# Causal attention with relative bias, then gated feed-forward, both layer-normalised

A Trainium2 kernel in Tile, and a series of changes to it. Each change is traced through the code, then its result is given.

The kernel walks 64 units (8 batches by 8 head pairs), each with eight 128-row score blocks taken in the order `ORDER`, so its main loop has 512 steps plus two to empty the pipeline. TensorE makes projections, scores and outputs in PSUM; VectorE adds bias, finds maxima and transposes 32 by 32 blocks; ScalarE does exponentials and PSUM copies; GpSimd normalises; sync DMAs load rows and the attention weights and move the transposed blocks across partitions. Between attention steps the loop pops stages from three Python lists: `out_q` (output projection and first residual), `ffn_q` (feed-forward) and `in_q` (the next batch's normalised input). Tiles share slots by tag, for example one slot for each of `y0` to `y3` and two for `ao`, and the dependencies and slot releases tracked for those tiles order the engines, and the body enters `tc.manual_schedule()`, which by its name keeps code order.

## The reference

~~~python
import numpy as np
import jax
import jax.numpy as jnp
def _softmax(x, axis=-1):
    return jax.nn.softmax(x, axis=axis)
def _gelu(x):
    return jax.nn.gelu(x, approximate=True)
def _silu(x):
    return jax.nn.silu(x)
def _sigmoid(x):
    return jax.nn.sigmoid(x)
def _layernorm(x, axis=-1, eps=1e-05):
    m = jnp.mean(x, axis=axis, keepdims=True)
    v = jnp.var(x, axis=axis, keepdims=True)
    return (x - m) / jnp.sqrt(v + eps)
def _scatter_add(tgt, idx, src, axis=0):
    return tgt.at[idx].add(src)
def _segment_sum(src, seg, n):
    return jax.ops.segment_sum(src, seg, n)
kernel_name = 'mk_sandwich_d1_jaxref_r4_41892a'
def setup_inputs(seed: int=0):
    np.random.seed(seed)
    _w = jnp.asarray
    def _L0_attn_setup():
        import jax, jax.numpy as jnp
        import numpy as np
        B, T, C = (4, 512, 256)
        H, D = (16, 64)
        MAX_REL = 16
        NUM_BUCKETS = 2 * MAX_REL + 1
        key = jax.random.key(seed)
        ks = jax.random.split(key, 7)
        x = jax.random.normal(ks[0], (B, T, C), dtype=jnp.float32)
        Wq = jax.random.normal(ks[1], (H, C, D), dtype=jnp.float32) * 0.02
        Wk = jax.random.normal(ks[2], (H, C, D), dtype=jnp.float32) * 0.02
        Wv = jax.random.normal(ks[3], (H, C, D), dtype=jnp.float32) * 0.02
        Wp = jax.random.normal(ks[4], (H * D, C), dtype=jnp.float32) * 0.02
        bp = jnp.zeros((C,), dtype=jnp.float32)
        rel_table = jax.random.normal(ks[5], (NUM_BUCKETS, H), dtype=jnp.float32) * 0.02
        return {'x': x, 'Wq': Wq, 'Wk': Wk, 'Wv': Wv, 'Wp': Wp, 'bp': bp, 'rel_table': rel_table}
    _L0_attn_in = _L0_attn_setup()
    def _L0_ffn_setup():
        import jax, jax.numpy as jnp
        import numpy as np
        DIM = 256
        def _reference_tuple_inner(x, W_r, W_k, W_v, mu_r, mu_k):
            B, T, C = x.shape
            x_prev = jnp.concatenate([jnp.zeros((B, 1, C), x.dtype), x[:, :-1, :]], axis=1)
            xr = mu_r * x + (1.0 - mu_r) * x_prev
            xk = mu_k * x + (1.0 - mu_k) * x_prev
            r = jax.nn.sigmoid(jnp.einsum('btc,dc->btd', xr, W_r))
            k = jnp.einsum('btc,dc->btd', xk, W_k)
            k_act = jnp.square(jax.nn.relu(k))
            out = r * jnp.einsum('btc,dc->btd', k_act, W_v)
            new_state = x[:, -1, :]
            return (out, new_state)
        key = jax.random.key(seed)
        ks = jax.random.split(key, 6)
        B, T, C = (8, 512, DIM)
        x = jax.random.normal(ks[0], (B, T, C), dtype=jnp.float32)
        s = 1.0 / np.sqrt(C)
        W_r = jax.random.uniform(ks[1], (C, C), jnp.float32, -s, s)
        W_k = jax.random.uniform(ks[2], (C, C), jnp.float32, -s, s)
        W_v = jax.random.uniform(ks[3], (C, C), jnp.float32, -s, s)
        mu_r = jax.random.uniform(ks[4], (C,), jnp.float32)
        mu_k = jax.random.uniform(ks[5], (C,), jnp.float32)
        return {'x': x, 'W_r': W_r, 'W_k': W_k, 'W_v': W_v, 'mu_r': mu_r, 'mu_k': mu_k}
    _L0_ffn_in = _L0_ffn_setup()
    _d = {'L0_attn_x': _L0_attn_in['x'], 'L0_attn_Wq': _L0_attn_in['Wq'], 'L0_attn_Wk': _L0_attn_in['Wk'], 'L0_attn_Wv': _L0_attn_in['Wv'], 'L0_attn_Wp': _L0_attn_in['Wp'], 'L0_attn_bp': _L0_attn_in['bp'], 'L0_attn_rel_table': _L0_attn_in['rel_table'], 'L0_ffn_W_r': _L0_ffn_in['W_r'], 'L0_ffn_W_k': _L0_ffn_in['W_k'], 'L0_ffn_W_v': _L0_ffn_in['W_v'], 'L0_ffn_mu_r': _L0_ffn_in['mu_r'], 'L0_ffn_mu_k': _L0_ffn_in['mu_k']}
    _x0 = _d['L0_attn_x']
    _d['L0_attn_x'] = jax.random.normal(jax.random.fold_in(jax.random.key(seed), 1), (8, 1024, 256), dtype=_x0.dtype)
    del _x0
    return _d
def reference(L0_attn_x, L0_attn_Wq, L0_attn_Wk, L0_attn_Wv, L0_attn_Wp, L0_attn_bp, L0_attn_rel_table, L0_ffn_W_r, L0_ffn_W_k, L0_ffn_W_v, L0_ffn_mu_r, L0_ffn_mu_k):
    def _L0_attn_ref(x, Wq, Wk, Wv, Wp, bp, rel_table):
        import jax, jax.numpy as jnp
        import numpy as np
        B, T, C = (4, 512, 256)
        H, D = (16, 64)
        MAX_REL = 16
        NUM_BUCKETS = 2 * MAX_REL + 1
        Tq = x.shape[1]
        pos = jnp.arange(Tq)
        rel = pos[None, :] - pos[:, None]
        idx = jnp.clip(rel + MAX_REL, 0, NUM_BUCKETS - 1)
        bias = rel_table[idx]
        bias = jnp.transpose(bias, (2, 0, 1))
        q = jnp.einsum('btc,hcd->bhtd', x, Wq)
        k = jnp.einsum('btc,hcd->bhtd', x, Wk)
        v = jnp.einsum('btc,hcd->bhtd', x, Wv)
        scale = 1.0 / jnp.sqrt(jnp.float32(D))
        scores = jnp.einsum('bhtd,bhsd->bhts', q, k) * scale + bias[None]
        causal = jnp.tril(jnp.ones((Tq, Tq), dtype=bool))
        scores = jnp.where(causal[None, None], scores, jnp.float32(-jnp.inf))
        w = jax.nn.softmax(scores, axis=-1)
        out = jnp.einsum('bhts,bhsd->bhtd', w, v)
        out = jnp.transpose(out, (0, 2, 1, 3)).reshape(x.shape[0], Tq, H * D)
        return out @ Wp + bp
    def _L0_ffn_ref(x, W_r, W_k, W_v, mu_r, mu_k):
        import jax, jax.numpy as jnp
        import numpy as np
        DIM = 256
        def _reference_tuple_inner(x, W_r, W_k, W_v, mu_r, mu_k):
            B, T, C = x.shape
            x_prev = jnp.concatenate([jnp.zeros((B, 1, C), x.dtype), x[:, :-1, :]], axis=1)
            xr = mu_r * x + (1.0 - mu_r) * x_prev
            xk = mu_k * x + (1.0 - mu_k) * x_prev
            r = jax.nn.sigmoid(jnp.einsum('btc,dc->btd', xr, W_r))
            k = jnp.einsum('btc,dc->btd', xk, W_k)
            k_act = jnp.square(jax.nn.relu(k))
            out = r * jnp.einsum('btc,dc->btd', k_act, W_v)
            new_state = x[:, -1, :]
            return (out, new_state)
        return _reference_tuple_inner(x, W_r, W_k, W_v, mu_r, mu_k)[0]
    x = L0_attn_x
    x = x + _layernorm(_L0_attn_ref(_layernorm(x, axis=-1), L0_attn_Wq, L0_attn_Wk, L0_attn_Wv, L0_attn_Wp, L0_attn_bp, L0_attn_rel_table), axis=-1)
    x = x + _layernorm(_L0_ffn_ref(_layernorm(x, axis=-1), L0_ffn_W_r, L0_ffn_W_k, L0_ffn_W_v, L0_ffn_mu_r, L0_ffn_mu_k), axis=-1)
    return x
_drawn_inputs = setup_inputs
def setup_inputs(seed=0):
    import zlib
    import numpy as np
    out = dict(_drawn_inputs(seed))
    spreads = {'L0_attn_bp': (0.0, 0.1)}
    factors = {'L0_attn_Wq': 3.981, 'L0_attn_Wk': 3.997, 'L0_attn_rel_table': 24.807}
    for name, (base, spread) in spreads.items():
        noise = np.random.default_rng([zlib.crc32(name.encode()), seed]).standard_normal(out[name].shape)
        drawn = base * np.exp(spread * noise) if base else spread * noise
        out[name] = jnp.asarray(drawn.astype(out[name].dtype))
    for name, factor in factors.items():
        out[name] = (out[name] * factor).astype(out[name].dtype)
    return out
~~~

## The kernel

This version passes the check below.

~~~python
from contextlib import ExitStack
import concourse.bass as bass
import concourse.tile as tile
from concourse import mybir
from concourse.masks import make_identity
from concourse._compat import with_exitstack
F32 = mybir.dt.float32
AF = mybir.ActivationFunctionType
ALU = mybir.AluOpType
AX = mybir.AxisListType
PSUM = bass.MemoryType.PSUM
EPS = 1e-5
MAX_REL = 16
MASKED = -1e30
ORDER = (7, 1, 6, 0, 5, 3, 4, 2)
@with_exitstack
def tile_attn_ffn_block(
    ctx: ExitStack,
    tc: tile.TileContext,
    x: bass.AP,
    Wq: bass.AP,
    Wk: bass.AP,
    Wv: bass.AP,
    Wp: bass.AP,
    bp: bass.AP,
    rel_table: bass.AP,
    W_r: bass.AP,
    W_k: bass.AP,
    W_v: bass.AP,
    mu_r: bass.AP,
    mu_k: bass.AP,
    out: bass.AP,
):
    nc = tc.nc
    B, T, C = x.shape
    H, _, D = Wq.shape
    P = 128
    NT = T // P
    NC = C // P
    NPAIR = H // 2
    NCP = NT // 2
    CT = 2 * P
    HB = 512
    BW = P + MAX_REL
    WL = P - 1 + BW
    QD = 32
    NQ = P // QD
    QSCALE = D**-0.5
    assert (NT, NC) == (8, 2)
    const = ctx.enter_context(tc.tile_pool(name="const", bufs=1))
    ctx.enter_context(tc.manual_schedule())
    ident = const.tile([P, P], F32, name="ident")
    make_identity(nc, ident)
    wp_sb = const.tile([P, NPAIR, C], F32, name="wp_sb")
    wrT = const.tile([P, NC, C], F32, name="wrT")
    wkT = const.tile([P, NC, C], F32, name="wkT")
    wvT = const.tile([P, NC, C], F32, name="wvT")
    bp_bc = const.tile([P, C], F32, name="bp_bc")
    mu = const.tile([P, 2, NC], F32, name="mu")
    onem = const.tile([P, 2, NC], F32, name="onem")
    bm = const.tile([P, H, BW], F32, name="bm")
    mhalf = const.tile([P, 2], F32, name="mhalf")
    nc.gpsimd.memset(mhalf, -0.5)
    dram = ctx.enter_context(tc.tile_pool(name="dram", bufs=1, space=bass.MemoryType.DRAM))
    ps_l = ctx.enter_context(tc.tile_pool(name="ps_l", bufs=1, space=PSUM))
    ps_h = ctx.enter_context(tc.tile_pool(name="ps_h", bufs=1, space=PSUM))
    ps_m = ctx.enter_context(tc.tile_pool(name="ps_m", bufs=2, space=PSUM))
    small = ctx.enter_context(tc.tile_pool(name="small", bufs=4))
    ins = ctx.enter_context(tc.tile_pool(name="ins", bufs=2))
    acts = ctx.enter_context(tc.tile_pool(name="acts", bufs=2))
    def pm_tile(name):
        return ps_m.tile([P, HB], F32, tag="pm", name=name)
    def load_rows(b, c, what):
        t = ins.tile(
            [P, 2, C], F32, tag=what, name=f"{what}_{b}_{c}", bufs=2 if what == "xin" else 1
        )
        nc.sync.dma_start(
            t, x[b, c * CT : (c + 1) * CT, :].rearrange("(n p) c -> p n c", p=P)
        )
        return t
    def load_weights(pr):
        res = []
        for name, w in (("wq", Wq), ("wk", Wk), ("wv", Wv)):
            t = ins.tile([P, NC, P], F32, tag=name, name=f"{name}_{pr}")
            for cc in range(NC):
                nc.sync.dma_start(
                    t[:, cc, :].rearrange("p (h d) -> p h d", d=D),
                    w[2 * pr : 2 * pr + 2, cc * P : (cc + 1) * P, :].rearrange("h p d -> p h d"),
                )
            res.append(t)
        return res
    def norm_stats(src, what):
        st = small.tile([P, 2, 6], F32, tag="st", name=f"st_{what}")
        mv = small.tile([P, 2, 2], F32, tag="mv", name=f"mv_{what}")
        for i in range(2):
            nc.vector.bn_stats(st[:, i, :], src[:, i, :])
            nc.vector.bn_aggr(mv[:, i, :], st[:, i, :])
        ve = small.tile([P, 2], F32, tag="ve", name=f"ve_{what}")
        nc.vector.tensor_scalar(ve, mv[:, :, 1], EPS, None, ALU.add)
        rs = small.tile([P, 2], F32, tag="rs", name=f"rs_{what}")
        nc.gpsimd.tensor_tensor(rs, ve, mhalf, ALU.pow)
        nb = small.tile([P, 2], F32, tag="nb", name=f"nb_{what}")
        nc.vector.scalar_tensor_tensor(nb, mv[:, :, 0], -1.0, rs, ALU.mult, ALU.mult)
        return rs, nb
    def normed(dst, src, rn):
        rs, nb = rn
        for i in range(2):
            nc.gpsimd.tensor_scalar(
                dst[:, i, :], src[:, i, :], rs[:, i : i + 1], nb[:, i : i + 1], ALU.mult, ALU.add
            )
    def turned(dst, src, what):
        pm = pm_tile(f"pm_t_{what}")
        pmv = pm.rearrange("p (c t) -> p c t", c=NC)
        for k in range(2):
            for cc in range(NC):
                nc.tensor.transpose(
                    pmv[:, cc, k * P : (k + 1) * P], src[:, k, cc * P : (cc + 1) * P], ident
                )
        nc.scalar.copy(dst, pmv)
    first_rows = [load_rows(0, c, "xin") for c in range(2)]
    first_w = load_weights(0)
    with tc.tile_pool(name="prep", bufs=1) as prep:
        tab = prep.tile([P, MAX_REL + 1, H], F32, name="tab")
        nc.scalar.dma_start(
            tab.rearrange("p k h -> p (k h)"),
            rel_table[0 : MAX_REL + 1, :].rearrange("k h -> (k h)").partition_broadcast(P),
        )
        raws = []
        for src in (W_r, W_k, W_v):
            raw = prep.tile([P, NC, C], F32, tag="raw", name="raw", bufs=3)
            nc.scalar.dma_start(raw, src.rearrange("(k p) c -> p k c", p=P))
            raws.append(raw)
        nc.scalar.dma_start(bp_bc, bp.partition_broadcast(P))
        for i, m in enumerate((mu_r, mu_k)):
            nc.scalar.dma_start(mu[:, i, :], m.rearrange("(k p) -> p k", p=P))
        line = prep.tile([P, H, WL], F32, name="line")
        nc.gpsimd.memset(line[:, :, 0:P], 0.0)
        nc.gpsimd.memset(line[:, :, P + MAX_REL : WL], MASKED)
        nc.vector.tensor_tensor(
            line[:, :, P : P + MAX_REL],
            tab[:, 1 : MAX_REL + 1, :].rearrange("p k h -> p h k"),
            tab[:, 0:1, :].rearrange("p k h -> p h k").to_broadcast([P, H, MAX_REL]),
            ALU.subtract,
        )
        skew = dram.tile([P, H * WL], F32, name="skew")
        nc.sync.dma_start(skew, line.rearrange("p h w -> p (h w)"))
        moved = bass.AP(
            tensor=skew.tensor,
            offset=skew.offset + P - 1,
            ap=[[H * WL - 1, P], [WL, H], [1, BW]],
        )
        nc.sync.dma_start(bm, moved)
        nc.vector.tensor_scalar(onem, mu, -1.0, 1.0, ALU.mult, ALU.add)
        for raw, dst, scale in zip(raws, (wrT, wkT, wvT), (1.0, 1.0, 0.5)):
            pm = pm_tile("pm_w")
            pmv = pm.rearrange("p (c t) -> p c t", c=NC)
            for cc in range(NC):
                for dd in range(NC):
                    nc.tensor.transpose(
                        pmv[:, cc, dd * P : (dd + 1) * P], raw[:, dd, cc * P : (cc + 1) * P], ident
                    )
            nc.scalar.mul(dst, pmv, scale)
    nc.sync.dma_start(wp_sb, Wp.rearrange("(k p) c -> p k c", p=P))
    turnp = ctx.enter_context(tc.tile_pool(name="turnp", bufs=1))
    turn_l = turnp.tile([P, NT, NQ, 2, 2, QD], F32, name="turn_l")
    nc.vector.memset(turn_l[:, NT - 1, :, 0, :, :], 0.0)
    turn_h = turnp.tile([P, NT // 2, NQ, 2, 2, QD], F32, name="turn_h")
    nc.vector.memset(turn_h[:, 1, :, 0, :, :], 0.0)
    nc.vector.memset(turn_h[:, 3, :, 0, :, :], 0.0)
    def stages_in(b, halves):
        for c in range(NCP):
            box = {}
            def s0(c=c, box=box):
                box["x"] = first_rows[c] if b == 0 and c < 2 else load_rows(b, c, "xin")
            def s1(c=c, box=box):
                box["rn"] = norm_stats(box["x"], f"in_{b}_{c}")
            def s2(c=c, box=box):
                xn = acts.tile([P, 2, C], F32, tag="xn", name=f"xn_in_{b}_{c}")
                normed(xn, box["x"], box["rn"])
                box["xn"] = xn
            def s3(c=c, box=box):
                if c % 2 == 0:
                    halves.append(
                        acts.tile([P, NC, HB], F32, tag=f"xnT{c // 2}", name=f"xnT_{b}_{c // 2}")
                    )
                o = (c % 2) * CT
                turned(halves[c // 2][:, :, o : o + CT], box["xn"], f"in_{b}_{c}")
            yield from (s0, s1, s2, s3)
    def stages_out(b, c, oT, ys):
        box = {}
        def s0():
            box["x"] = load_rows(b, c, "xre")
            box["ao"] = acts.tile([P, 2, C], F32, tag="ao", name=f"ao_{b}_{c}")
        def mm(k):
            def go():
                pm = pm_tile(f"pm_p_{b}_{c}_{k}")
                for pr in range(NPAIR):
                    nc.tensor.matmul(
                        pm[:, :C],
                        oT[pr, c][:, k * P : (k + 1) * P],
                        wp_sb[:, pr, :],
                        start=(pr == 0),
                        stop=(pr == NPAIR - 1),
                    )
                nc.vector.tensor_tensor(box["ao"][:, k, :], pm[:, :C], bp_bc, ALU.add)
            return go
        def s3():
            box["rn"] = norm_stats(box["ao"], f"ao_{b}_{c}")
        def s4():
            y = acts.tile([P, 2, C], F32, tag=f"y{c}", name=f"y_{b}_{c}", bufs=1)
            normed(y, box["ao"], box["rn"])
            nc.gpsimd.tensor_tensor(y, y, box["x"], ALU.add)
            ys[c] = y
        return [s0, mm(0), mm(1), s3, s4]
    def stages_ffn(b, c, ys, carry):
        box = {}
        def s0():
            box["rn"] = norm_stats(ys[c], f"y_{b}_{c}")
        def s1():
            box["yn"] = acts.tile([P, 2, C], F32, tag="xn", name=f"yn_{b}_{c}")
            normed(box["yn"], ys[c], box["rn"])
        def s2():
            ynT = acts.tile([P, NC, CT + 1], F32, tag="ynT", name=f"ynT_{b}_{c}", bufs=1)
            if c == 0:
                nc.gpsimd.memset(ynT[:, :, 0], 0.0)
            else:
                nc.gpsimd.tensor_copy(ynT[:, :, 0], carry[0])
            turned(ynT[:, :, 1 : CT + 1], box["yn"], f"y_{b}_{c}")
            if c + 1 < NCP:
                carry[:] = [small.tile([P, NC], F32, tag="carry", name=f"carry_{b}_{c}")]
                nc.gpsimd.tensor_copy(carry[0], ynT[:, :, CT])
            box["ynT"] = ynT
        def mix(w, name):
            def go():
                ynT = box["ynT"]
                t = acts.tile([P, NC, CT], F32, tag=name, name=f"{name}_{b}_{c}", bufs=1)
                for cc in range(NC):
                    nc.scalar.mul(t[:, cc, :], ynT[:, cc, 0:CT], onem[:, w, cc : cc + 1])
                    nc.vector.scalar_tensor_tensor(
                        t[:, cc, :],
                        ynT[:, cc, 1 : CT + 1],
                        mu[:, w, cc : cc + 1],
                        t[:, cc, :],
                        ALU.mult,
                        ALU.add,
                    )
                box[name] = t
            return go
        def keys():
            pm = pm_tile(f"pm_k_{b}_{c}")
            pmv = pm.rearrange("p (k f) -> p k f", k=2)
            for dd in range(NC):
                for cc in range(NC):
                    nc.tensor.matmul(
                        pmv[:, dd, :],
                        wkT[:, cc, dd * P : (dd + 1) * P],
                        box["xk"][:, cc, :],
                        start=(cc == 0),
                        stop=(cc == NC - 1),
                    )
            ka = acts.tile([P, NC, CT], F32, tag="ka", name=f"ka_{b}_{c}", bufs=1)
            nc.scalar.activation(ka, pmv, AF.Relu)
            nc.gpsimd.tensor_tensor(ka, ka, ka, ALU.mult)
            box["ka"] = ka
        def second(lhs, w, what):
            pm = pm_tile(f"pm_{what}_{b}_{c}")
            pmv = pm.rearrange("p (k f) -> p k f", k=2)
            for kk in range(2):
                for cc in range(NC):
                    nc.tensor.matmul(
                        pmv[:, kk, :],
                        lhs[:, cc, kk * P : (kk + 1) * P],
                        w[:, cc, :],
                        start=(cc == 0),
                        stop=(cc == NC - 1),
                    )
            return pmv
        def gate():
            r = acts.tile([P, 2, C], F32, tag="r", name=f"r_{b}_{c}", bufs=1)
            nc.scalar.activation(r, second(box["xr"], wrT, "r"), AF.Tanh, scale=0.5)
            box["r"] = r
        def values():
            f = acts.tile([P, 2, C], F32, tag="ao", name=f"f_{b}_{c}")
            nc.vector.scalar_tensor_tensor(
                f, box["r"], 1.0, second(box["ka"], wvT, "v"), ALU.add, ALU.mult
            )
            box["f"] = f
        def s8():
            box["rn2"] = norm_stats(box["f"], f"f_{b}_{c}")
        def s9():
            f = box["f"]
            normed(f, f, box["rn2"])
            nc.gpsimd.tensor_tensor(f, f, ys[c], ALU.add)
            nc.sync.dma_start(
                out[b, c * CT : (c + 1) * CT, :].rearrange("(n p) c -> p n c", p=P), f
            )
        return [s0, s1, s2, mix(1, "xk"), mix(0, "xr"), keys, gate, values, s8, s9]
    def project(b, pr, name, w, g, half, dst, scale):
        pm = pm_tile(f"pm_{name}_{b}_{pr}_{g}")
        for cc in range(NC):
            nc.tensor.matmul(
                pm, w[:, cc, :], half[:, cc, :], start=(cc == 0), stop=(cc == NC - 1)
            )
        nc.scalar.mul(dst[:, g * HB : (g + 1) * HB], pm, scale)
    def project_v(b, pr, w, g, half, v):
        pm = pm_tile(f"pm_v_{b}_{pr}_{g}")
        pmv = pm.rearrange("p (k f) -> p k f", f=P)
        for k in range(NT // 2):
            for cc in range(NC):
                nc.tensor.matmul(
                    pmv[:, k, :],
                    half[:, cc, k * P : (k + 1) * P],
                    w[:, cc, :],
                    start=(cc == 0),
                    stop=(cc == NC - 1),
                )
        nc.scalar.copy(v[:, g * NT // 2 : (g + 1) * NT // 2, :], pmv)
    def scores(st, tb):
        n = (tb + 1) * P
        pool, size, tag = (ps_l, T, "sl") if n > HB else (ps_h, HB, "sh")
        s = pool.tile([P, 2, size], F32, tag=tag, name=f"s_{st['what']}_{tb}")
        for c0 in range(0, n, HB):
            c1 = min(n, c0 + HB)
            for hh in range(2):
                rows = slice(hh * D, (hh + 1) * D)
                nc.tensor.matmul(
                    s[:, hh, c0:c1],
                    st["q"][rows, tb * P : (tb + 1) * P],
                    st["k"][rows, c0:c1],
                    start=True,
                    stop=True,
                )
        return s
    def attend(st, k, o):
        pm = pm_tile(f"pm_o_{st['what']}_{k}")
        d = st["d"][k]
        for jt in range(2 * k + 2):
            for hh in range(2):
                rows = slice(hh * D, (hh + 1) * D)
                if jt <= 2 * k:
                    dst = pm[rows, :CT].rearrange("p (g j) -> p g j", j=QD)
                    src = d[:, jt, :, :, hh, :].rearrange("p q t j -> p (q t) j")
                else:
                    dst = pm[rows, :CT].rearrange("p (q t j) -> p q t j", t=2, j=QD)[:, :, 1, :]
                    src = d[:, jt, :, 1, hh, :]
                nc.tensor.matmul(
                    dst,
                    st["v"][:, jt, rows],
                    src,
                    start=(jt == 0),
                    stop=(jt == 2 * k + 1),
                )
        nc.scalar.copy(
            o.rearrange("p (t q j) -> p t q j", t=2, j=QD),
            pm[:, :CT].rearrange("p (q t j) -> p t q j", t=2, j=QD),
        )
    units = [(b, pr) for b in range(B) for pr in range(NPAIR)]
    NU = len(units)
    xnT = {b: [] for b in range(B)}
    oT = {b: {} for b in range(B)}
    ys = {b: {} for b in range(B)}
    state = {}
    weights = {0: first_w}
    def unit(u):
        if u not in state:
            b, pr = units[u]
            state[u] = {
                "what": f"{b}_{pr}",
                "q": acts.tile([P, T], F32, tag="q", name=f"q_{b}_{pr}"),
                "k": acts.tile([P, T], F32, tag="k", name=f"k_{b}_{pr}"),
                "v": acts.tile([P, NT, P], F32, tag="v", name=f"v_{b}_{pr}"),
                "d": {},
            }
        return state[u]
    def do_qk(u, name, g):
        if u < NU:
            b, pr = units[u]
            i, scale = {"q": (0, QSCALE), "k": (1, 1.0)}[name]
            project(b, pr, name, weights[u][i], g, xnT[b][g], unit(u)[name], scale)
    def do_v(u, g):
        b, pr = units[u]
        project_v(b, pr, weights[u][2], g, xnT[b][g], unit(u)["v"])
    def do_av(u, k):
        if u >= 0:
            b, pr = units[u]
            o = acts.tile([P, CT], F32, tag=f"oT{k}", name=f"oT_{b}_{pr}_{k}", bufs=NPAIR + 1)
            attend(state[u], k, o)
            oT[b][pr, k] = o
    def soft_a(u, tb, s):
        n = (tb + 1) * P
        w = min(n, BW)
        pr = units[u][1]
        nc.vector.tensor_tensor(
            s[:, :, n - w : n], s[:, :, n - w : n], bm[:, 2 * pr : 2 * pr + 2, BW - w :], ALU.add
        )
        nmax = small.tile([P, 2], F32, tag="nmax", name=f"nmax_{u}_{tb}")
        nc.vector.tensor_reduce(nmax, s[:, :, :n], AX.X, ALU.max, negate=True)
        tot = small.tile([P, 2], F32, tag="tot", name=f"tot_{u}_{tb}")
        return {"u": u, "tb": tb, "s": s, "nmax": nmax, "tot": tot, "p": []}
    def soft_exp(z, hh):
        n = (z["tb"] + 1) * P
        size, tag = (T, "pl") if n > HB else (HB, "ph")
        p = acts.tile([P, size], F32, tag=tag, name=f"p_{z['u']}_{z['tb']}_{hh}", bufs=3)
        nc.scalar.activation(
            p[:, :n],
            z["s"][:, hh, :n],
            AF.Exp,
            bias=z["nmax"][:, hh : hh + 1],
            scale=1.0,
            accum_out=z["tot"][:, hh : hh + 1],
        )
        z["p"].append(p)
    def soft_scale(z):
        n = (z["tb"] + 1) * P
        rcp = small.tile([P, 2], F32, tag="rcp", name=f"rcp_{z['u']}_{z['tb']}")
        nc.vector.reciprocal(rcp, z["tot"])
        for hh in range(2):
            p = z["p"][hh]
            nc.gpsimd.tensor_scalar(
                p[:, :n], p[:, :n], rcp[:, hh : hh + 1], 1.0, ALU.mult, ALU.mult
            )
    def turn(z, hh):
        tb = z["tb"]
        n = (tb + 1) * P
        buf = turn_l if n > HB else turn_h
        nc.vector.transpose(
            buf[:, : tb + 1, :, tb % 2, hh, :].rearrange("p a r j -> p (a r) j"),
            z["p"][hh][:, :n].rearrange("p (a j) -> p a j", j=QD),
        )
    def shuffle(u, k):
        nj = 2 * k + 2
        big = nj > NT // 2
        buf = turn_l if big else turn_h
        d = turnp.tile(
            [P, NT if big else NT // 2, NQ, 2, 2, QD],
            F32,
            tag="dl" if big else "dh",
            name=f"d_{u}_{k}",
        )
        for r in range(NQ):
            for q in range(NQ):
                nc.sync.dma_start(
                    d[r * QD : (r + 1) * QD, :nj, q, :, :, :].rearrange("p a t h j -> p a (t h j)"),
                    buf[q * QD : (q + 1) * QD, :nj, r, :, :, :].rearrange("p a t h j -> p a (t h j)"),
                )
        state[u]["d"][k] = d
    steps = [(u, tb) for u in range(NU) for tb in ORDER]
    def run_all(stages):
        for s in stages:
            s()
    run_all(stages_in(0, xnT[0]))
    for name in "kq":
        for g in range(2):
            do_qk(0, name, g)
    out_q, ffn_q, in_q, carry = [], [], [], []
    started = [False] * B
    live = {}
    live[0] = scores(unit(0), ORDER[0])
    soft = {}
    for i in range(len(steps) + 2):
        u, it = divmod(i, NT)
        b = min(u, NU - 1) // NPAIR
        pr = u % NPAIR
        if i + 1 < len(steps):
            nu, ntb = steps[i + 1]
            live[i + 1] = scores(unit(nu), ntb)
        fill = []
        if it == 0 and u < NU:
            fill = [lambda: do_v(u, 0)]
            if u + 1 < NU:
                weights[u + 1] = load_weights(units[u + 1][1])
            if pr == 0 and b + 1 < B:
                in_q = list(stages_in(b + 1, xnT[b + 1]))
        elif it == 1 and u < NU:
            fill = [lambda: do_v(u, 1)]
        elif it == 2:
            fill = [lambda: do_av(u - 1, 2)]
        elif it == 3:
            fill = [lambda: do_av(u - 1, 1)]
        elif it == 4:
            fill = [lambda: do_qk(u + 1, "k", 0), lambda: do_qk(u + 1, "q", 1)]
        elif it == 5:
            fill = [lambda: do_qk(u + 1, "k", 1)]
        elif it == 6:
            fill = [lambda: do_av(u, 3), lambda: do_qk(u + 1, "q", 0)]
        elif it == 7:
            fill = [lambda: do_av(u, 0)]
        if fill:
            fill[0]()
        if i < len(steps):
            soft[i] = soft_a(*steps[i], live.pop(i))
            soft_exp(soft[i], 0)
        for f in fill[1:]:
            f()
        if i < len(steps):
            soft_exp(soft[i], 1)
        if 0 <= i - 1 < len(steps):
            soft_scale(soft[i - 1])
        if i - 2 >= 0:
            z = soft.pop(i - 2)
            for hh in range(2):
                turn(z, hh)
            if (i - 2) % NT in (2, 3, 6, 7):
                shuffle(z["u"], z["tb"] // 2)
        done = None
        if it in (6, 7) and pr == NPAIR - 1 and u < NU:
            done = (b, 3 if it == 6 else 0)
        elif it in (2, 3) and pr == 0 and u > 0 and u < NU:
            done = (b - 1, 2 if it == 2 else 1)
        if ffn_q and it != 6:
            ffn_q.pop(0)()
        if out_q:
            out_q.pop(0)()
            if 0 in ys[turn_of] and not ffn_q and not started[turn_of]:
                started[turn_of] = True
                for c in range(NCP):
                    ffn_q += stages_ffn(turn_of, c, ys[turn_of], carry)
        if done:
            turn_of = done[0]
            out_q += stages_out(*done, oT[done[0]], ys[done[0]])
        if in_q and it % 2 == 1:
            in_q.pop(0)()
        if u < NU and it == 3 and pr == NPAIR - 1:
            run_all(in_q)
            in_q = []
    run_all(out_q)
    b = B - 1
    for k in (2, 1):
        do_av(NU - 1, k)
    for k in (2, 1):
        run_all(stages_out(b, k, oT[b], ys[b]))
    for c in [] if started[b] else range(NCP):
        run_all(stages_ffn(b, c, ys[b], carry))
    run_all(ffn_q)
_INS = [
    "L0_attn_x",
    "L0_attn_Wq",
    "L0_attn_Wk",
    "L0_attn_Wv",
    "L0_attn_Wp",
    "L0_attn_bp",
    "L0_attn_rel_table",
    "L0_ffn_W_r",
    "L0_ffn_W_k",
    "L0_ffn_W_v",
    "L0_ffn_mu_r",
    "L0_ffn_mu_k",
]
_OUTS = [((8, 1024, 256), "float32")]
def kernel(**inputs):
    import numpy as _np
    import concourse.bacc as _bacc
    import concourse.tile as _tile
    from concourse import mybir as _mybir
    from concourse.bass_utils import run_bass_kernel_spmd as _run
    nc = _bacc.Bacc("TRN2", target_bir_lowering=False, num_devices=1)
    arrays, args = {}, []
    for name in _INS:
        a = _np.ascontiguousarray(inputs[name])
        arrays[f"in_{name}_dram"] = a
        args.append(nc.dram_tensor(f"in_{name}_dram", a.shape, _mybir.dt.from_np(a.dtype), kind="ExternalInput").ap())
    for i, (shape, dtype) in enumerate(_OUTS):
        dt = _mybir.dt.from_np(_np.dtype(dtype))
        args.append(nc.dram_tensor(f"out_{i}_dram", shape, dt, kind="ExternalOutput").ap())
    with _tile.TileContext(nc) as tc:
        tile_attn_ffn_block(tc, *args)
    r = _run(nc, [arrays], core_ids=[0])
    got = tuple(r.results[0][f"out_{i}_dram"] for i in range(len(_OUTS)))
    return got[0]
~~~

## The check

Each version is built for the chip and then run in the instruction-level simulator with its race detector on. The run must end, and the outputs must be finite and agree with the reference within bounds. A version can fail by a data race (a PSUM bank conflict among them), a semaphore race, a deadlock, NaN or inf, wrong values, a read of memory that it has not written, or a refusal by the build. The simulator fills memory that was never written with NaN and refuses most reads of bytes that still belong to an earlier tile. Tile gives a tile its slot at its first write; tiles of one tag take their slots in the order in which the code first writes them, while other ready work may be reordered; a deadlock over slots is found when the kernel is built.

## Change 1, to the kernel above

~~~diff
--- before.py
+++ after.py
@@ -334,10 +334,15 @@
     def attend(st, k, o):
         pm = pm_tile(f"pm_o_{st['what']}_{k}")
         d = st["d"][k]
+        long = 2 * k + 2 > NT // 2
         for jt in range(2 * k + 2):
             for hh in range(2):
                 rows = slice(hh * D, (hh + 1) * D)
-                if jt <= 2 * k:
+                if not long:
+                    t0 = 0 if jt <= 2 * k else 1
+                    dst = pm[rows, t0 * P : CT].rearrange("p (t j) -> p t j", j=P)
+                    src = d[:, jt, t0:2, hh, :]
+                elif jt <= 2 * k:
                     dst = pm[rows, :CT].rearrange("p (g j) -> p g j", j=QD)
                     src = d[:, jt, :, :, hh, :].rearrange("p q t j -> p (q t) j")
                 else:
~~~

The change gives `attend` a separate branch for the short row blocks, which writes `pm` in `(t j)` column order and reads `d` as `d[:, jt, t0:2, hh, :]`. Two things are to be checked: whether the closing `nc.scalar.copy` reads `pm` in the column order that the short-block matmuls wrote, and whether the slice of `d` matches the axes in which `shuffle` lays that tile out.

With the change `long` is false for `k` 0 and 1, and their matmuls are meant to put query `t * P + j` in column `t * P + j` of `pm`. The closing `nc.scalar.copy` is untouched: it takes query `t * 128 + q * 32 + j` from column `q * 64 + t * 32 + j`. The two orders agree in two of eight 32-column groups, so short blocks would come out permuted. That fault concerns values and shows only when the kernel runs.

`shuffle` still allocates `d` with `[P, NT if big else NT // 2, NQ, 2, 2, QD]`, six axes: p, a, q, t, h, j. In `d[:, jt, t0:2, hh, :]` the range `t0:2` falls on q, `hh` falls on t, and h and j stay whole. With `t0` 0 that is 2 * 2 * 32 = 128 moving columns, while `dst` covers `pm[rows, 0:CT]`, 256 columns.

The first short call is `do_av(u, 0)` at `it == 7` of unit 0. Its `jt` 0 matmul offers 128 columns for 256 outputs while the kernel is being traced, so this fault is met first.

Verdict: the build refuses it.

Result: the version was refused by the build.

~~~text
AssertionError: matmul output free dimension mismatch: expected 128 (rhs free dimension), but got 256
  line 494, in tile_attn_ffn_block: fill[0]()
  line 492, in <lambda>: fill = [lambda: do_av(u, 0)]
  line 392, in do_av: attend(state[u], k, o)
  line 351, in attend: nc.tensor.matmul(
~~~

## Change 2, to the kernel above

~~~diff
--- before.py
+++ after.py
@@ -452,8 +452,7 @@
     for name in "kq":
         for g in range(2):
             do_qk(0, name, g)
-    out_q, ffn_q, in_q, carry = [], [], [], []
-    started = [False] * B
+    out_q, ffn_q, in_q = [], [], []
     live = {}
     live[0] = scores(unit(0), ORDER[0])
     soft = {}
@@ -507,31 +506,31 @@
             done = (b, 3 if it == 6 else 0)
         elif it in (2, 3) and pr == 0 and u > 0 and u < NU:
             done = (b - 1, 2 if it == 2 else 1)
-        if ffn_q and it != 6:
-            ffn_q.pop(0)()
         if out_q:
             out_q.pop(0)()
-            if 0 in ys[turn_of] and not ffn_q and not started[turn_of]:
-                started[turn_of] = True
+        elif ffn_q and it not in (6, 7):
+            ffn_q.pop(0)()
+        if done:
+            out_q += stages_out(*done, oT[done[0]], ys[done[0]])
+            if done[1] == 1:
+                carry = []
                 for c in range(NCP):
-                    ffn_q += stages_ffn(turn_of, c, ys[turn_of], carry)
-        if done:
-            turn_of = done[0]
-            out_q += stages_out(*done, oT[done[0]], ys[done[0]])
+                    ffn_q += stages_ffn(done[0], c, ys[done[0]], carry)
         if in_q and it % 2 == 1:
             in_q.pop(0)()
         if u < NU and it == 3 and pr == NPAIR - 1:
             run_all(in_q)
             in_q = []
     run_all(out_q)
+    run_all(ffn_q)
     b = B - 1
     for k in (2, 1):
         do_av(NU - 1, k)
     for k in (2, 1):
         run_all(stages_out(b, k, oT[b], ys[b]))
-    for c in [] if started[b] else range(NCP):
+    carry = []
+    for c in range(NCP):
         run_all(stages_ffn(b, c, ys[b], carry))
-    run_all(ffn_q)
 _INS = [
     "L0_attn_x",
     "L0_attn_Wq",
~~~

The change runs `ffn_q` only when `out_q` is empty, fills it once a batch's last `stages_out` is queued, and drains it after the loop. Two things are to be checked: whether the `ao` slots shared by `stages_out` and `values` are released before code that waits for them, and whether all `stages_ffn` reads of each `y{c}` tile precede the next batch's write of that tag.

Tag `ao` has two slots. Batch 0 puts 40 stages in `ffn_q` at i = 67, when `out_q` holds 15, so `out_q` is empty after i = 82. By i = 125 `ffn_q` has been popped 33 times, ending with `s2` of `c` 3. No `f` tile is live there, and `ao` does not block `stages_out(1, 3)`.

Tag `y3` has one slot. Batch 0's tile keeps it until `s9` of `c` 3, one of the seven stages left. `out_q` is non-empty again through i = 146, yet at i = 131 `s4` of `stages_out(1, 3)` writes batch 1's `y3` on GpSimd. `tc.manual_schedule()`, read by its name, keeps code order, and the Trainium skill ("PSUM — Partial Sum Buffer") calls VectorE and GpSimdE queues strict FIFO. The add in `s9` therefore stands behind the write that waits for it.

At i = 131 `in_q` also queues `norm_stats`: its `pow` is stuck on GpSimd, so VectorE stops at `nb`. `soft_a` for block 5 never reads the only `sl` slot, and `scores` for block 4 waits for that slot.

Verdict: it deadlocks.

Result: the version deadlocked.

~~~text
DeadlockException: Deadlock detected!
Tile y_1_3_5980 (needed by I-5981, InstTensorScalarPtr from kernel.py::108) is waiting for a slot of tag 'y3' of pool 'acts' (bufs=1); all of that tag's slots are held by y_0_3_2992.
Tile s_2_0_4_6044 (needed by I-6045, InstMatmult from kernel.py::326) is waiting for a slot of tag 'sl' of pool 'ps_l' (bufs=1); all of that tag's slots are held by s_2_0_5_5950.
If the tiles on a line above must be live at the same time, raise bufs= for their tag or give some of them another tag.
  line 564, in kernel: with _tile.TileContext(nc) as tc:
~~~

## Change 3, to the kernel above

~~~diff
--- before.py
+++ after.py
@@ -80,7 +80,7 @@
         return t
     def load_weights(pr):
         res = []
-        for name, w in (("wq", Wq), ("wk", Wk), ("wv", Wv)):
+        for name, w in (("wq", Wq), ("wk", Wk)):
             t = ins.tile([P, NC, P], F32, tag=name, name=f"{name}_{pr}")
             for cc in range(NC):
                 nc.sync.dma_start(
@@ -88,6 +88,12 @@
                     w[2 * pr : 2 * pr + 2, cc * P : (cc + 1) * P, :].rearrange("h p d -> p h d"),
                 )
             res.append(t)
+        t = ins.tile([P, 2, NC, D], F32, tag="wv", name=f"wv_{pr}")
+        nc.sync.dma_start(
+            t.rearrange("p h c d -> p (h c) d"),
+            Wv[2 * pr : 2 * pr + 2].rearrange("h (c p) d -> p (h c) d", p=P),
+        )
+        res.append(t)
         return res
     def norm_stats(src, what):
         st = small.tile([P, 2, 6], F32, tag="st", name=f"st_{what}")
@@ -164,9 +170,6 @@
     turnp = ctx.enter_context(tc.tile_pool(name="turnp", bufs=1))
     turn_l = turnp.tile([P, NT, NQ, 2, 2, QD], F32, name="turn_l")
     nc.vector.memset(turn_l[:, NT - 1, :, 0, :, :], 0.0)
-    turn_h = turnp.tile([P, NT // 2, NQ, 2, 2, QD], F32, name="turn_h")
-    nc.vector.memset(turn_h[:, 1, :, 0, :, :], 0.0)
-    nc.vector.memset(turn_h[:, 3, :, 0, :, :], 0.0)
     def stages_in(b, halves):
         for c in range(NCP):
             box = {}
@@ -334,10 +337,15 @@
     def attend(st, k, o):
         pm = pm_tile(f"pm_o_{st['what']}_{k}")
         d = st["d"][k]
+        long = 2 * k + 2 > NT // 2
         for jt in range(2 * k + 2):
             for hh in range(2):
                 rows = slice(hh * D, (hh + 1) * D)
-                if jt <= 2 * k:
+                if not long:
+                    t0 = 0 if jt <= 2 * k else 1
+                    dst = pm[rows, t0 * P : CT].rearrange("p (t j) -> p t j", j=P)
+                    src = d[:, jt, t0:2, hh, :]
+                elif jt <= 2 * k:
                     dst = pm[rows, :CT].rearrange("p (g j) -> p g j", j=QD)
                     src = d[:, jt, :, :, hh, :].rearrange("p q t j -> p (q t) j")
                 else:
@@ -350,10 +358,13 @@
                     start=(jt == 0),
                     stop=(jt == 2 * k + 1),
                 )
-        nc.scalar.copy(
-            o.rearrange("p (t q j) -> p t q j", t=2, j=QD),
-            pm[:, :CT].rearrange("p (q t j) -> p t q j", t=2, j=QD),
-        )
+        if long:
+            nc.scalar.copy(
+                o.rearrange("p (t q j) -> p t q j", t=2, j=QD),
+                pm[:, :CT].rearrange("p (q t j) -> p t q j", t=2, j=QD),
+            )
+        else:
+            nc.scalar.copy(o, pm[:, :CT])
     units = [(b, pr) for b in range(B) for pr in range(NPAIR)]
     NU = len(units)
     xnT = {b: [] for b in range(B)}
@@ -419,31 +430,47 @@
             nc.gpsimd.tensor_scalar(
                 p[:, :n], p[:, :n], rcp[:, hh : hh + 1], 1.0, ALU.mult, ALU.mult
             )
-    def turn(z, hh):
+    def turn_long(z, hh):
         tb = z["tb"]
         n = (tb + 1) * P
-        buf = turn_l if n > HB else turn_h
         nc.vector.transpose(
-            buf[:, : tb + 1, :, tb % 2, hh, :].rearrange("p a r j -> p (a r) j"),
+            turn_l[:, : tb + 1, :, tb % 2, hh, :].rearrange("p a r j -> p (a r) j"),
             z["p"][hh][:, :n].rearrange("p (a j) -> p a j", j=QD),
         )
     def shuffle(u, k):
         nj = 2 * k + 2
-        big = nj > NT // 2
-        buf = turn_l if big else turn_h
-        d = turnp.tile(
-            [P, NT if big else NT // 2, NQ, 2, 2, QD],
-            F32,
-            tag="dl" if big else "dh",
-            name=f"d_{u}_{k}",
-        )
+        d = turnp.tile([P, NT, NQ, 2, 2, QD], F32, tag="dl", name=f"d_{u}_{k}")
         for r in range(NQ):
             for q in range(NQ):
                 nc.sync.dma_start(
                     d[r * QD : (r + 1) * QD, :nj, q, :, :, :].rearrange("p a t h j -> p a (t h j)"),
-                    buf[q * QD : (q + 1) * QD, :nj, r, :, :, :].rearrange("p a t h j -> p a (t h j)"),
+                    turn_l[q * QD : (q + 1) * QD, :nj, r, :, :, :].rearrange(
+                        "p a t h j -> p a (t h j)"
+                    ),
                 )
         state[u]["d"][k] = d
+    def turn_short(z):
+        tb, u = z["tb"], z["u"]
+        k, m = tb // 2, tb + 1
+        if tb % 2:
+            state[u]["d"][k] = turnp.tile(
+                [P, NT // 2, 2, 2, P], F32, tag="dh", name=f"d_{u}_{k}"
+            )
+        d = state[u]["d"][k]
+        both = 2 * m * P <= HB
+        for hh in range(2):
+            if hh == 0 or not both:
+                pm = pm_tile(f"pm_x_{u}_{tb}_{hh}")
+                pmv = pm.rearrange("p (a j) -> p a j", j=P)
+            o = hh * m if both else 0
+            for j in range(m):
+                nc.tensor.transpose(pmv[:, o + j, :], z["p"][hh][:, j * P : (j + 1) * P], ident)
+            if not both:
+                nc.scalar.copy(d[:, :m, tb % 2, hh, :], pmv[:, :m, :])
+        if both:
+            nc.scalar.copy(
+                d[:, :m, tb % 2, :, :], pmv[:, : 2 * m, :].rearrange("p (h a) j -> p a h j", h=2)
+            )
     steps = [(u, tb) for u in range(NU) for tb in ORDER]
     def run_all(stages):
         for s in stages:
@@ -498,10 +525,13 @@
             soft_scale(soft[i - 1])
         if i - 2 >= 0:
             z = soft.pop(i - 2)
-            for hh in range(2):
-                turn(z, hh)
-            if (i - 2) % NT in (2, 3, 6, 7):
-                shuffle(z["u"], z["tb"] // 2)
+            if z["tb"] >= NT // 2:
+                for hh in range(2):
+                    turn_long(z, hh)
+                if z["tb"] % 2 == 0:
+                    shuffle(z["u"], z["tb"] // 2)
+            else:
+                turn_short(z)
         done = None
         if it in (6, 7) and pr == NPAIR - 1 and u < NU:
             done = (b, 3 if it == 6 else 0)
~~~

The change loads `wv` with one DMA into a `[P, 2, NC, D]` tile and transposes the short probability blocks on the tensor engine in `turn_short`. Two things are to be checked: whether each `dh` tile is fully read by `attend` before `turn_short` first writes the next, and whether `w[:, cc, :]` in `project_v` selects contraction block `cc` of both heads.

Tag `dh` has one slot. `turn_short` starts a tile at an odd `tb`: block 1 at `it == 3`, block 3 at `it == 7`. `attend` reads the `k` 0 tile from `do_av(u, 0)` at `it == 7`, and the `k` 1 tile from `do_av(u - 1, 1)` at the next unit's `it == 3`. Both run as `fill[0]()`, above the `turn_short` call of the same iteration, so every read of a tile is issued before the copy that takes its slot. This place holds.

`load_weights` now lays `wv` out as `[P, 2, NC, D]`, axes p, h, c, d. `project_v` still reads `w[:, cc, :]`, which puts `cc` on h and leaves c and d whole: 2 * 64 = 128 columns. That fits `pmv[:, k, :]`, so no shape check objects.

Step `cc` 1 then multiplies input block 1 by head 1's weights, with columns split by contraction block. Columns 0 to 63 receive block 0 of head 1 where block 1 of head 0 belongs. `v` is wrong in every unit, and the attention output with it.

Verdict: it gives wrong values.

Result: the version gave wrong values.

~~~text
output 0 (8, 1024, 256): relative error 2.864e-01 (under 2e-2 is asked for); farthest at (5, 14, 222): 4.04406213760376 for -0.6880075931549072
~~~

## Change 4, to the kernel above

~~~diff
--- before.py
+++ after.py
@@ -80,7 +80,7 @@
         return t
     def load_weights(pr):
         res = []
-        for name, w in (("wq", Wq), ("wk", Wk), ("wv", Wv)):
+        for name, w in (("wq", Wq), ("wk", Wk)):
             t = ins.tile([P, NC, P], F32, tag=name, name=f"{name}_{pr}")
             for cc in range(NC):
                 nc.sync.dma_start(
@@ -88,6 +88,12 @@
                     w[2 * pr : 2 * pr + 2, cc * P : (cc + 1) * P, :].rearrange("h p d -> p h d"),
                 )
             res.append(t)
+        t = ins.tile([P, 2, NC, D], F32, tag="wv", name=f"wv_{pr}")
+        nc.sync.dma_start(
+            t.rearrange("p h c d -> p (h c) d"),
+            Wv[2 * pr : 2 * pr + 2].rearrange("h (c p) d -> p (h c) d", p=P),
+        )
+        res.append(t)
         return res
     def norm_stats(src, what):
         st = small.tile([P, 2, 6], F32, tag="st", name=f"st_{what}")
@@ -164,9 +170,6 @@
     turnp = ctx.enter_context(tc.tile_pool(name="turnp", bufs=1))
     turn_l = turnp.tile([P, NT, NQ, 2, 2, QD], F32, name="turn_l")
     nc.vector.memset(turn_l[:, NT - 1, :, 0, :, :], 0.0)
-    turn_h = turnp.tile([P, NT // 2, NQ, 2, 2, QD], F32, name="turn_h")
-    nc.vector.memset(turn_h[:, 1, :, 0, :, :], 0.0)
-    nc.vector.memset(turn_h[:, 3, :, 0, :, :], 0.0)
     def stages_in(b, halves):
         for c in range(NCP):
             box = {}
@@ -310,7 +313,7 @@
                 nc.tensor.matmul(
                     pmv[:, k, :],
                     half[:, cc, k * P : (k + 1) * P],
-                    w[:, cc, :],
+                    w[:, :, cc, :],
                     start=(cc == 0),
                     stop=(cc == NC - 1),
                 )
@@ -334,10 +337,15 @@
     def attend(st, k, o):
         pm = pm_tile(f"pm_o_{st['what']}_{k}")
         d = st["d"][k]
+        long = 2 * k + 2 > NT // 2
         for jt in range(2 * k + 2):
             for hh in range(2):
                 rows = slice(hh * D, (hh + 1) * D)
-                if jt <= 2 * k:
+                if not long:
+                    t0 = 0 if jt <= 2 * k else 1
+                    dst = pm[rows, t0 * P : CT].rearrange("p (t j) -> p t j", j=P)
+                    src = d[:, jt, t0:2, hh, :]
+                elif jt <= 2 * k:
                     dst = pm[rows, :CT].rearrange("p (g j) -> p g j", j=QD)
                     src = d[:, jt, :, :, hh, :].rearrange("p q t j -> p (q t) j")
                 else:
@@ -419,31 +427,47 @@
             nc.gpsimd.tensor_scalar(
                 p[:, :n], p[:, :n], rcp[:, hh : hh + 1], 1.0, ALU.mult, ALU.mult
             )
-    def turn(z, hh):
+    def turn_long(z, hh):
         tb = z["tb"]
         n = (tb + 1) * P
-        buf = turn_l if n > HB else turn_h
         nc.vector.transpose(
-            buf[:, : tb + 1, :, tb % 2, hh, :].rearrange("p a r j -> p (a r) j"),
+            turn_l[:, : tb + 1, :, tb % 2, hh, :].rearrange("p a r j -> p (a r) j"),
             z["p"][hh][:, :n].rearrange("p (a j) -> p a j", j=QD),
         )
     def shuffle(u, k):
         nj = 2 * k + 2
-        big = nj > NT // 2
-        buf = turn_l if big else turn_h
-        d = turnp.tile(
-            [P, NT if big else NT // 2, NQ, 2, 2, QD],
-            F32,
-            tag="dl" if big else "dh",
-            name=f"d_{u}_{k}",
-        )
+        d = turnp.tile([P, NT, NQ, 2, 2, QD], F32, tag="dl", name=f"d_{u}_{k}")
         for r in range(NQ):
             for q in range(NQ):
                 nc.sync.dma_start(
                     d[r * QD : (r + 1) * QD, :nj, q, :, :, :].rearrange("p a t h j -> p a (t h j)"),
-                    buf[q * QD : (q + 1) * QD, :nj, r, :, :, :].rearrange("p a t h j -> p a (t h j)"),
+                    turn_l[q * QD : (q + 1) * QD, :nj, r, :, :, :].rearrange(
+                        "p a t h j -> p a (t h j)"
+                    ),
                 )
         state[u]["d"][k] = d
+    def turn_short(z):
+        tb, u = z["tb"], z["u"]
+        k, m = tb // 2, tb + 1
+        if tb % 2:
+            state[u]["d"][k] = turnp.tile(
+                [P, NT // 2, 2, 2, P], F32, tag="dh", name=f"d_{u}_{k}"
+            )
+        d = state[u]["d"][k]
+        both = 2 * m * P <= HB
+        for hh in range(2):
+            if hh == 0 or not both:
+                pm = pm_tile(f"pm_x_{u}_{tb}_{hh}")
+                pmv = pm.rearrange("p (a j) -> p a j", j=P)
+            o = hh * m if both else 0
+            for j in range(m):
+                nc.tensor.transpose(pmv[:, o + j, :], z["p"][hh][:, j * P : (j + 1) * P], ident)
+            if not both:
+                nc.scalar.copy(d[:, :m, tb % 2, hh, :], pmv[:, :m, :])
+        if both:
+            nc.scalar.copy(
+                d[:, :m, tb % 2, :, :], pmv[:, : 2 * m, :].rearrange("p (h a) j -> p a h j", h=2)
+            )
     steps = [(u, tb) for u in range(NU) for tb in ORDER]
     def run_all(stages):
         for s in stages:
@@ -498,10 +522,13 @@
             soft_scale(soft[i - 1])
         if i - 2 >= 0:
             z = soft.pop(i - 2)
-            for hh in range(2):
-                turn(z, hh)
-            if (i - 2) % NT in (2, 3, 6, 7):
-                shuffle(z["u"], z["tb"] // 2)
+            if z["tb"] >= NT // 2:
+                for hh in range(2):
+                    turn_long(z, hh)
+                if z["tb"] % 2 == 0:
+                    shuffle(z["u"], z["tb"] // 2)
+            else:
+                turn_short(z)
         done = None
         if it in (6, 7) and pr == NPAIR - 1 and u < NU:
             done = (b, 3 if it == 6 else 0)
~~~

The change loads `wv` with one DMA, indexes it as `w[:, :, cc, :]` in `project_v`, and builds short `d` tiles by tensor-engine transposes in `turn_short`. Two things are to be checked: whether `w[:, :, cc, :]` yields contraction block `cc` with columns in head order, and whether the copy ending `attend` reads `pm` in the column order written for short blocks.

`load_weights` fills `t[p, h, c, d]` from head `2 * pr + h`, input row `c * P + p`. The slice `w[:, :, cc, :]` fixes c and leaves h and d, 2 * 64 = 128 columns. Column `h * 64 + d` of `pmv[:, k, :]` thus sums both input blocks against their own blocks of head h, the order that `st["v"][:, jt, rows]` takes apart. This place holds.

For `k` 0 and 1 `long` is false, and the matmuls write `pm` through `"p (t j) -> p t j"` with `j=P`: query `t * 128 + j` is in column `t * 128 + j`. The copy that ends `attend` has no branch. It fills column `t * 128 + q * 32 + j` of `o` from column `q * 64 + t * 32 + j` of `pm`.

The two columns coincide only for (t, q) = (0, 0) and (1, 3). Query 32 receives column 64, query 128 receives column 32, and 192 of 256 queries are misplaced. All 256 columns were written, so nothing unwritten is read; 384 of rows 0 to 511 of each batch carry other queries' attention.

Verdict: it gives wrong values.

Result: the version gave wrong values.

~~~text
output 0 (8, 1024, 256): relative error 2.638e-01 (under 2e-2 is asked for); farthest at (0, 38, 26): -1.5760741233825684 for 3.1873221397399902
~~~
